# A change to a kernel

A Trainium2 kernel in raw Bass. Each change is traced through the code before it is run; then its result is given, and at the end why.

## The inputs

From the reference program:

~~~python
kernel_name = 'mk_gnn_ffn_d1_gnn_r8_c554b6'
~~~

The reference program's inputs, by name, type and shape:

~~~text
x: float32 [1250, 768]
src: int32 [20000]
dst: int32 [20000]
L0_gnn_Wsrc: float32 [2, 768, 768]
L0_gnn_bsrc: float32 [2, 768]
L0_gnn_Wdst: float32 [2, 768, 768]
L0_gnn_bdst: float32 [2, 768]
L0_gnn_attn: float32 [2, 8, 96]
L0_gnn_ln_w: float32 [2, 768]
L0_gnn_ln_b: float32 [2, 768]
L0_gnn_on_w: float32 [768]
L0_gnn_on_b: float32 [768]
L0_ffn_ln1_w: float32 [768]
L0_ffn_ln1_b: float32 [768]
L0_ffn_ln2_w: float32 [768]
L0_ffn_ln2_b: float32 [768]
L0_ffn_attn_qkv_w: float32 [768, 2304]
L0_ffn_attn_qkv_b: float32 [2304]
L0_ffn_attn_proj_w: float32 [768, 768]
L0_ffn_attn_proj_b: float32 [768]
L0_ffn_w_g: float32 [768, 8]
L0_ffn_exp_fc_w: float32 [8, 768, 3072]
L0_ffn_exp_fc_b: float32 [8, 1, 3072]
L0_ffn_exp_proj_w: float32 [8, 3072, 768]
L0_ffn_exp_proj_b: float32 [8, 1, 768]
~~~

## The kernel

This version passes the check below. Parts that the changes do not touch are left out, as marked.

~~~python
from contextlib import ExitStack
import concourse.bass as bass
from concourse import mybir
ALU = mybir.AluOpType
ACT = mybir.ActivationFunctionType
AX = mybir.AxisListType
F32 = mybir.dt.float32
F32R = mybir.dt.float32r
BF16 = mybir.dt.bfloat16
I32 = mybir.dt.int32
U32 = mybir.dt.uint32
N, D = 1250, 768
P, NT = 125, 10
KC = D // 128
# ... lines 15 to 21 stand in the diff
CH = 16
CE = E // CH
NH, HD = 12, 64
PAIRS = NH // 2
NX, F = 8, 4 * D
CAP = 390
SLOTS = NX * CAP
FG = 12
FJ = F // 128 // FG
ROWS = [(0, 128), (128, 128), (256, 128), (384, 6)]
# ... lines 32 to 36 left out
def past(t, n):
    return not isinstance(t, int) or t >= n
class Chain:
    def __init__(self, eng, sem, base=0):
        self.eng, self.sem, self.base, self.n = eng, sem, base, 0
    def do(self, ins):
        ins.then_inc(self.sem, 1)
        self.n += 1
    def wait(self):
        self.eng.wait_ge(self.sem, self.base + self.n)
# ... lines 47 to 49 left out
def laps(eng, n, body):
    body(0)
    with eng.Fori(1, n) as i:
        body(i)
def build(nc, a, out):
    with ExitStack() as top:
        def sb(name, shape, dt=F32, ctx=top):
            return ctx.enter_context(nc.sbuf_tensor(name, shape, dt))
        def ps(name, shape, ctx, dt=F32):
            return ctx.enter_context(nc.psum_tensor(name, shape, dt))
        live = []
        def sem(name):
            live.append(nc.alloc_semaphore(name=name))
            return live[-1]
# ... lines 64 to 73 left out
        hs_dram = dram("hs_dram", (N, DX))
        hd_dram = dram("hd_dram", (N, DX))
        logit_dram = dram("logit_dram", (GH, ETP * EP))
# ... lines 77 to 89 left out
        lanes = sb("lanes", [128, P], F32, edge)
        src_item = sb("src_item", [128, ITEMS], I32, edge)
        dst_idx = sb("dst_idx", [128, ETP], I32, edge)
        dst_rel = sb("dst_rel", [128, ITEMS], F32, edge)
# ... lines 94 to 98 left out
        def layer_norm(ch, source, dest, temps, w=None, b=None):
# ... lines 100 to 107 left out
            nc.vector.tensor_scalar(rstd[:, :], mv[:, :, 1], LN_EPS, None, ALU.add).then_inc(var_ready, 1)
# ... lines 109 to 124 left out
        def norm_temps(ctx, name):
            return (sb(f"{name}_stats", [P, NT, 12], F32, ctx), sb(f"{name}_mv", [P, NT, 2], F32, ctx),
                    sb(f"{name}_rstd", [P, NT], F32, ctx), sem(f"{name}_var_ready"), sem(f"{name}_std_ready"))
        def turn_pe(pe, source, bank, turned, taken):
            k = 0
            for c in range(KC):
                for t0, n in GROUPS:
                    if k >= len(bank):
                        pe.wait_ge(taken, k - len(bank) + 1)
                    for t in range(n):
                        ins = nc.tensor.transpose(bank[k % len(bank)][:, t * P:t * P + P],
                                                  source[:, t0 + t, c * 128:c * 128 + 128], ident[0:P, 0:P])
                    ins.then_inc(turned, 1)
                    k += 1
        def turn_act(act, dest, bank, turned, taken):
            k = 0
            for c in range(KC):
                for t0, n in GROUPS:
                    act.wait_ge(turned, k + 1)
                    nc.scalar.copy(dest[:, c, t0 * P:(t0 + n) * P], bank[k % len(bank)][:, 0:n * P]).then_inc(taken, 1)
                    k += 1
        TURNS = KC * len(GROUPS)
        with ExitStack() as ctx:
# ... lines 148 to 169 left out
            x_in, src_in, dst_in, dc_in = sem("x_in"), sem("src_in"), sem("dst_in"), sem("dc_in")
            padded, consts, iota_done = sem("padded"), sem("consts"), sem("iota_done")
            v0, src_turned, dst_turned = sem("v0"), sem("src_turned"), sem("dst_turned")
            floats, dst_f_ready, first_ready, below_ready, cut_ready = (
                sem("floats"), sem("dst_f_ready"), sem("first_ready"), sem("below_ready"), sem("cut_ready"))
            pair_ready, pair_out, pair_in, zeroed = sem("pair_ready"), sem("pair_out"), sem("pair_in"), sem("zeroed")
            full = ET - 1 - 128
            with nc.Block() as block:
                @block.sync
                def _(sp):
                    sp.dma_start(x[:, :, :], rows(a["x"])).then_inc(x_in, 16)
                    sp.wait_ge(padded, 2)
                    for name, ra, rb, s in (("src", rows_a, rows_b, src_in), ("dst", drows_a, drows_b, dst_in)):
                        v = a[name]
                        sp.dma_start(ra[:, :], v[0:128 * EP].rearrange("(t e) -> t e", e=EP)).then_inc(s, 16)
# ... lines 185 to 196 left out
                def _(act):
                    act.wait_ge(consts, 3)
                    act.dma_start(slot_in[0:SLOTS, :].rearrange("(p r) d -> p r d", p=120),
                                  zero[:, :].unsqueeze(1).to_broadcast([120, SLOTS // 120, D])).then_inc(zeroed, 16)
# ... lines 201 to 231 left out
                def _(dve):
# ... lines 233 to 275 left out
                    dve.wait_ge(dc_in, 16 * GH)
# ... lines 277 to 284 left out
                    dve.sem_inc(pair_ready, 1)
# ... lines 286 to 293 left out
        with nc.Fori(0, L) as l:
            with ExitStack() as ctx:
# ... lines 296 to 302 left out
                w_in, b_in, turned, taken = sem("w_in"), sem("b_in"), sem("turned"), sem("taken")
                lin_done, v1 = sem("lin_done"), sem("v1_")
                stored = [sem(f"stored{k}_") for k in range(2)]
                PER = 3
                with nc.Block() as block:
                    @block.sync
                    def _(sp):
# ... lines 310 to 312 left out
                        for k, name in enumerate(("bsrc", "bdst")):
                            sp.dma_start(bias[:, k, :], spread(a[f"L0_gnn_{name}"][bass.ds(l, 1)].rearrange("a d -> (a d)"), P)).then_inc(b_in, 16)
                        sp.dma_start(att[:, :], spread(a["L0_gnn_attn"][bass.ds(l, 1)].rearrange("a h d -> (a h d)"), P)
                                     ).then_inc(b_in, 16)
                        for t in range(NT):
                            for k, table in enumerate((hs_dram, hd_dram)):
                                sp.wait_ge(v1, PER * (2 * t + k + 1) + 1)
                                sp.dma_start(table[t * P:t * P + P, :], rowx[k][:, :]).then_inc(stored[k], 16)
# ... lines 321 to 323 left out
                    def _(pe):
# ... lines 325 to 327 left out
                        for m in range(2 * NT):
# ... lines 329 to 331 left out
                            for half in range(2):
                                for c in range(KC):
                                    ins = nc.tensor.matmul(bank[2 * (m % 4) + half][0:P, 0:384],
                                                           hT[:, c, t * P:t * P + P],
                                                           w[k][:, c, 384 * half:384 * half + 384],
                                                           start=(c == 0), stop=(c == KC - 1))
                            ins.then_inc(lin_done, 1)
# ... lines 339 to 342 left out
                    def _(dve):
                        ch = Chain(dve, v1)
                        dve.wait_ge(b_in, 48)
                        ch.link(nc.vector.tensor_scalar(att[:, :], att[:, :], SLOPE, None, ALU.mult))
                        for m in range(2 * NT):
                            t, k = m // 2, m % 2
                            r = rowx[k]
                            dve.wait_ge(lin_done, m + 1)
                            if t:
                                dve.wait_ge(stored[k], 16 * t)
                            nc.vector.tensor_tensor(r[:, 0:384], bank[2 * (m % 4)][0:P, 0:384], bias[:, k, 0:384],
                                                    ALU.add)
                            ch.link(nc.vector.tensor_tensor(r[:, 384:D], bank[2 * (m % 4) + 1][0:P, 0:384],
                                                            bias[:, k, 384:D], ALU.add))
                            ch.link(nc.vector.tensor_tensor(prod[:, :], r[:, 0:D], att[:, :], ALU.mult))
                            ch.link(nc.vector.tensor_reduce(r[:, D:DX], prod[:, :].rearrange("p (h d) -> p h d", h=GH),
# ... lines 359 to 395 stand in the diff
                        pool.wait_ge(mask0, 1)
                        nc.gpsimd.affine_select(out=a8[:, :, :], in_=a8[:, :, :], compare_op=ALU.is_ge, fill=0.0, base=0,
                                                pattern=[[128, KC], [-GD, GH]], channel_multiplier=1).then_inc(mask0, 1)
                        pool.wait_ge(mask0, 2)
                        nc.gpsimd.affine_select(out=a8[:, :, :], in_=a8[:, :, :], compare_op=ALU.is_ge, fill=0.0,
# ... lines 401 to 419 stand in the diff
                        dve.wait_ge(a_turned, 1)
                        nc.vector.tensor_copy(acol[:, :], ap_[:, 0:KC]).then_inc(v2, 1)
                        dve.wait_ge(v2, 1)
                        dve.wait_ge(mask0, 3)
# ... lines 424 to 442 stand in the diff
                        nc.tensor.transpose(ap_[:, 0:KC], arow[:, :], ident[0:KC, 0:KC]).then_inc(a_turned, 1)
                        pe.wait_ge(a8_ready, 1)
                        def turn(t, j):
                            pe.wait_ge(z_ready, t + 1)
                            if past(t, 2):
                                pe.wait_ge(relu_done, t - 1)
                            for c in range(KC):
                                ins = nc.tensor.transpose(zt[j % 2][:, c * 128:c * 128 + 128],
                                                          gs[:, j, c * 128:c * 128 + 128], ident[:, :])
# ... lines 452 to 460 stand in the diff
                            nc.tensor.matmul(at, gs[:, j, D:DX], ident[:, :], start=False, stop=True
                                             ).then_inc(l_done, 1)
                        def lap(i):
                            for j in range(R):
                                turn(R * i + j, j)
                                if j:
                                    logits(R * i + j - 1, i, j - 1)
                            logits(R * i + R - 1, i, R - 1)
                        laps(pe, LAPS, lap)
                    @block.scalar
                    def _(act):
                        def lap(i):
                            for j in range(R):
                                t = R * i + j
                                act.wait_ge(z_turned, t + 1)
                                if past(t, 2):
                                    act.wait_ge(l_done, t - 1)
                                nc.scalar.activation(rz[:, j % 2, 0:512], zt[j % 2][:, 0:512], ACT.Relu)
                                nc.scalar.activation(rz[:, j % 2, 512:D], zt[j % 2][:, 512:D], ACT.Relu
                                                     ).then_inc(relu_done, 1)
                        laps(act, LAPS, lap)
                end_stage()
            with ExitStack() as ctx:
# ... lines 484 to 493 left out
                lt_in, v3, ends_ready, ends_out, ends_in, tops_ready, tops_out, tops_in = (
                    sem(n) for n in ("lt_in", "v3_", "ends_ready", "ends_out", "ends_in", "tops_ready",
                                          "tops_out", "tops_in"))
                less_ready, ex_ready, ex_out, blank_ready = (
                    sem("less_ready"), sem("ex_ready"), sem("ex_out"), sem("blank_ready"))
                with nc.Block() as block:
                    @block.sync
                    def _(sp):
                        for g in range(GH):
                            sp.dma_start(lt[g * CH:g * CH + CH, :],
                                         logit_dram[g, 0:E].rearrange("(c e) -> c e", e=CE)).then_inc(lt_in, 16)
# ... lines 505 to 507 left out
                        sp.dma_start(ends8[:, :], pair_dram.rearrange("(h c) k -> h (c k)", h=GH)).then_inc(ends_in, 16)
                        sp.wait_ge(tops_ready, 1)
                        sp.dma_start(top_dram.rearrange("(h c) k -> h (c k)", h=GH), fwd8[:, :]).then_inc(tops_out, 16)
# ... lines 511 to 518 left out
                        sp.wait_ge(ex_out, 16 * (GH + 1))
# ... lines 520 to 524 left out
                    def _(dve):
                        ch = Chain(dve, v3)
                        nc.vector.memset(blank[:, :], 0.0).then_inc(blank_ready, 1)
                        dve.wait_ge(lt_in, 16 * GH)
                        ch.do(nc.vector.tensor_tensor_scan(fwd[:, :], change[:, 0:CE], lt[:, :], -BIG, ALU.add, ALU.max))
                        ch.do(nc.vector.tensor_tensor_scan(bwd[:, ::-1], change[:, CE:0:-1], lt[:, ::-1], -BIG,
                                                           ALU.add, ALU.max))
# ... lines 532 to 536 left out
                        dve.sem_inc(ends_ready, 1)
                        dve.wait_ge(ends_in, 16)
                        ch.do(nc.vector.tensor_tensor_scan(fwd8[:, :], change2[:, 0:2 * CH], ends8[:, :], -BIG,
                                                           ALU.add, ALU.max))
                        ch.do(nc.vector.tensor_tensor_scan(bwd8[:, ::-1], change2[:, 2 * CH:0:-1], ends8[:, ::-1], -BIG,
                                                           ALU.add, ALU.max))
                        ch.wait()
                        nc.vector.tensor_tensor(fwd8[:, :], fwd8[:, :], bwd8[:, :], ALU.max).then_inc(tops_ready, 1)
                        dve.wait_ge(tops_in, 16)
                        for k, e in enumerate((0, CE - 1)):
                            ch.link(nc.vector.tensor_scalar(pen[:, :], dstc[:, :], dstc[:, e:e + 1], -BIG,
                                                            ALU.not_equal, ALU.mult))
                            ch.link(nc.vector.scalar_tensor_tensor(out=fwd[:, :], in0=pen[:, :], scalar=tops[:, k:k + 1],
                                                                   in1=fwd[:, :], op0=ALU.add, op1=ALU.max))
                        ch.link(nc.vector.tensor_tensor(fwd[:, :], lt[:, :], fwd[:, :], ALU.subtract))
# ... lines 552 to 563 stand in the diff
                sinv = sb("sinv", [P, NT, GH], F32, ctx)
                neg = sb("neg", [P, 2, D], F32, ctx)
# ... lines 566 to 579 stand in the diff
                        sp.dma_start(lnw[:, :], spread(a["L0_gnn_ln_w"][bass.ds(l, 1)].rearrange("a d -> (a d)"), P)).then_inc(ln_in, 16)
                        sp.dma_start(lnb[:, :], spread(a["L0_gnn_ln_b"][bass.ds(l, 1)].rearrange("a d -> (a d)"), P)).then_inc(ln_in, 16)
                        for q in range(4):
                            if q >= 2:
                                sp.wait_ge(ex_turned, q - 1)
                            sp.dma_start(exr[:, q % 2, :], ex_dram[:, q * Q * EP:(q + 1) * Q * EP]
                                         ).then_inc(ex_in[q % 2], 16)
                    @block.gpsimd
                    def _(pool):
                        def lap(i):
                            for j in range(R):
                                t = R * i + j
# ... lines 592 to 627 stand in the diff
                        root(act, temps)
                    @block.vector
                    def _(dve):
                        ch = Chain(dve, v4)
                        ch.do(nc.vector.memset(acc[:, :, :], 0.0))
                        ch.do(nc.vector.memset(exT[:, ETP + NT - 1:, :], 0.0))
# ... lines 634 to 663 stand in the diff
                                weigh(t, i, j)
                                if past(t, 1):
                                    add(t - 1, (j - 1) % R)
                        laps(dve, LAPS, lap)
                        add(ITEMS - 1, R - 1)
                        dve.wait_ge(added, ITEMS)
                        ch = Chain(dve, v5)
                        ch.link(nc.vector.tensor_scalar(sinv[:, :, :], acc[:, :, D:DX], 1e-30, None, ALU.max))
                        ch.link(nc.vector.reciprocal(sinv[:, :, :], sinv[:, :, :]))
                        for t in range(NT):
                            o3 = acc[:, t, 0:D].rearrange("p (h d) -> p h d", h=GH)
                            ch.do(nc.vector.tensor_tensor(o3, o3, sinv[:, t, :].unsqueeze(2).to_broadcast([P, GH, GD]),
                                                          ALU.mult))
                        ch.wait()
                        def elu_tail(t):
                            dve.wait_ge(exp_done, t + 1)
                            ch.link(nc.vector.scalar_tensor_tensor(out=acc[:, t, 0:D], in0=acc[:, t, 0:D], scalar=0.0,
                                                                   in1=neg[:, t % 2, :], op0=ALU.max, op1=ALU.add))
                            ch.do(nc.vector.scalar_tensor_tensor(out=h[:, t, :], in0=acc[:, t, 0:D], scalar=-1.0,
                                                                 in1=h[:, t, :], op0=ALU.add, op1=ALU.add))
                        for t in range(NT):
                            nc.vector.tensor_scalar(neg[:, t % 2, :], acc[:, t, 0:D], 0.0, None, ALU.min
                                                    ).then_inc(neg_ready, 1)
# ... lines 687 to 694 left out
        with ExitStack() as ctx:
# ... lines 696 to 699 left out
            on_in, v6 = sem("on_in"), sem("v6")
# ... lines 701 to 719 left out
        with ExitStack() as ctx:
# ... lines 721 to 736 left out
            part = sb("part", [P, 2, 3], F32, ctx)
# ... lines 738 to 741 left out
            S = [ps(f"S{k}_", [128, 3, 512], ctx) for k in range(2)]
            O = [ps(f"O{k}_", [128, 512], ctx) for k in range(2)]
            banks = [S[k][:, b, :] for k in range(2) for b in range(3)]
            (ln1_in, v7, normed, turned, taken, brow_in, b_turned, b_taken, bv_in, masks, w_in, qk_done, v_done,
             qk_taken, v_taken, s_done, low_ready, p_ready, p_turned, pt_act, pt_dve, o_done, o_taken, v8) = (
                sem(n) for n in ("ln1_in", "v7", "t_normed", "t_turned", "t_taken", "brow_in", "b_turned",
# ... lines 748 to 757 left out
            with nc.Block() as block:
                @block.sync
                def _(sp):
# ... lines 761 to 765 left out
                    def lap(i):
                        if past(i, 1):
                            sp.wait_ge(v_done, 3 * i)
                        for k in range(3):
                            sp.dma_start(wp[:, :, k, :], qkv_w[:, :, k, bass.ds(i * 128, 128)]).then_inc(w_in, 16)
# ... lines 771 to 781 left out
                def _(pe):
# ... lines 783 to 797 left out
                    def lap(i):
                        pe.wait_ge(w_in, 48 * (i + 1))
                        for k in range(2):
                            for b, (s, m) in enumerate(CHUNKS):
                                for c in range(KC):
                                    ins = nc.tensor.matmul(S[k][:, b, 0:m], wp[:, c, k, :], tT[:, c, s:s + m],
                                                           start=(c == 0), stop=(c == KC - 1))
                            ins.then_inc(qk_done, 1)
                        pe.wait_ge(qk_taken, 6 * i + 3)
                        for b, (t0, m) in enumerate(GROUPS):
                            for t in range(m):
                                for c in range(KC):
                                    ins = nc.tensor.matmul(S[0][0:P, b, t * 128:t * 128 + 128],
                                                           tT[:, c, (t0 + t) * P:(t0 + t) * P + P], wp[:, c, 2, :],
                                                           start=(c == 0), stop=(c == KC - 1))
                            ins.then_inc(v_done, 1)
# ... lines 814 to 816 left out
                        for n in range(IT + 1):
# ... lines 818 to 822 left out
                            if n < IT:
                                pe.wait_ge(p_ready, IT * i + n + 1)
                                for b, m in groups(n):
                                    for t in range(m):
                                        ins = nc.tensor.transpose(
# ... lines 828 to 830 left out
                            if n >= 1:
# ... lines 832 to 837 left out
                                for t in range(qi + 1):
                                    ins = nc.tensor.matmul(O[m % 2][0:P, 0:HD],
# ... lines 840 to 845 left out
                def _(act):
# ... lines 847 to 849 left out
                    def lap(i):
                        for k, to in enumerate((qT, kT)):
                            act.wait_ge(qk_done, 2 * i + k + 1)
                            for b, (s, m) in enumerate(CHUNKS):
                                nc.scalar.activation(to[:, s:s + m], S[k][:, b, 0:m], ACT.Identity,
                                                     bias=bcol[:, bass.ds(i + k * KC, 1)]).then_inc(qk_taken, 1)
                        for n in range(IT + 1):
                            if n < IT:
                                act.wait_ge(low_ready, IT * i + n + 1)
                                if n >= 2 or past(i, 1):
                                    act.wait_ge(p_turned, IT * i + n - 1)
                                    act.wait_ge(pt_dve, IT * i + n - 1)
                                for b, m in groups(n):
                                    ins = nc.scalar.activation(prob[:, n % 2, 4 * b * P:(4 * b + m) * P],
                                                               S[n % 2][0:P, b, 0:m * P], ACT.Exp,
                                                               bias=low[:, n % 2:n % 2 + 1], scale=HD ** -0.5,
                                                               accum_out=part[:, n % 2, b:b + 1])
                                ins.then_inc(p_ready, 1)
                            if n >= 1:
                                m = n - 1
                                act.wait_ge(p_turned, IT * i + m + 1)
                                if m >= 2 or past(i, 1):
                                    act.wait_ge(o_done, IT * i + m - 1)
                                k = groups(m)[0][1] * P
                                nc.scalar.copy(pT[:, m % 2, 0, 0:k], S[m % 2][0:P, 0, 0:k]).then_inc(pt_act, 1)
                    laps(act, PAIRS, lap)
                @block.vector
                def _(dve):
# ... lines 878 to 884 left out
                    def lap(i):
# ... lines 886 to 926 left out
        with ExitStack() as ctx:
# ... lines 928 to 935 left out
            wo_in, b_in, turned, taken, done, v9 = (
                sem(n) for n in ("wo_in", "bo_in", "o_turned", "oT_taken", "proj_done", "v9"))
            with nc.Block() as block:
# ... lines 939 to 946 left out
                def _(pe):
# ... lines 948 to 950 left out
                    for t in range(NT):
                        if t >= 4:
                            pe.wait_ge(v9, 3 * (t - 4) + 1)
                        for k in range(2):
                            for c in range(KC):
                                ins = nc.tensor.matmul(bank[2 * (t % 4) + k][0:P, 0:384], oT[:, c, t * P:t * P + P],
# ... lines 957 to 978 left out
        with ExitStack() as ctx:
# ... lines 980 to 986 left out
            which = sb("which", [P, NT, NX], U32, ctx)
# ... lines 988 to 990 left out
            hot = sb("hot", [P, 2, NT, NX], F32, ctx)
# ... lines 992 to 1001 left out
            turned, taken, wg_in, made, lg_done, gap_ready, exp_done, hot_ready, counted, v10, slots_ready, sent = (
                sem(n) for n in ("u_turned", "uT_taken", "wg_in", "made", "lg_done", "gap_ready", "gap_exp",
                                 "hot_ready", "counted", "v10", "slots_ready", "sent"))
            with nc.Block() as block:
# ... lines 1006 to 1009 left out
                def _(pool):
# ... lines 1011 to 1019 left out
                    for k in range(2):
                        for t in range(NT):
                            b = k * NT + t
                            nc.gpsimd.indirect_dma_start(
                                out=slot_in, in_=o[:, t, :], in_offset=None,
                                out_offset=bass.IndirectOffsetOnAxis(ap=slot_write[:, b:b + 1], axis=0)
# ... lines 1026 to 1028 left out
                def _(pe):
# ... lines 1030 to 1032 left out
                    for t in range(NT):
                        for c in range(KC):
                            ins = nc.tensor.matmul(lg_p[0:P, t * NX:t * NX + NX], uT[:, c, t * P:t * P + P],
# ... lines 1036 to 1101 left out
        with ExitStack() as ctx:
# ... lines 1103 to 1145 left out
            with nc.Block() as block:
                @block.sync
                def _(sp):
# ... lines 1149 to 1153 left out
                    def lap(e):
                        for g in range(FG):
                            if g >= R or past(e, 1):
                                sp.wait_ge(wf_split, FG * e + g - R + 1)
                            sp.dma_start(wf[:, g % R, :, :], fc_w[:, bass.ds(e * KC, KC), g * FW:(g + 1) * FW]
                                         ).then_inc(wf_in[g % R], 16)
                            if g >= R or past(e, 1):
                                sp.wait_ge(wj_split, FG * e + g - R + 1)
                            sp.dma_start(wj[:, g % R, :, :], pj_w[:, bass.ds(e * TILES + g * FJ, FJ), :]
                                         ).then_inc(wj_in[g % R], 16)
# ... lines 1164 to 1189 left out
                def _(pe):
# ... lines 1191 to 1196 left out
                    def product(bank, weights, moving, start, stop):
                        for k, (p, q) in enumerate(((0, 0), (0, 1), (1, 0))):
                            ins = nc.tensor.matmul(bank, weights[p], moving[q], start=(start and k == 0),
                                                   stop=(stop and k == 2))
                        return ins
                    def turn_in(e, c, bank):
                        pe.wait_ge(xs_in, 32 * (e + 1))
                        for s0, n in ROWS:
                            ins = nc.tensor.transpose(bank[:, s0:s0 + n],
# ... lines 1206 to 1208 left out
                    def turn_out(i, bank):
                        s0, n = ROWS[i // 2]
                        for c in range(3):
                            ins = nc.tensor.transpose(bank[0:n, c * 128:c * 128 + 128],
                                                      yT[:, 3 * (i % 2) + c, s0:s0 + n], ident[:, :])
                        ins.then_inc(y_turned, 1)
                    def lap(e, last):
# ... lines 1216 to 1227 left out
                        def up(g):
                            pe.wait_ge(wf_split, FG * e + g + 1)
                            for j in range(FJ):
                                bank = claim()
                                for c in range(KC):
                                    ins = product(bank[:, 0:CAP],
# ... lines 1234 to 1236 left out
                        def down(g, turns):
# ... lines 1238 to 1241 left out
                            for j in range(FJ):
                                for c in range(KC):
                                    ins = product(accu[c][:, 0:CAP],
# ... lines 1245 to 1273 left out
                def _(act):
                    act.wait_ge(bias_taken, 3)
                    def lap(e, last):
                        def high_fc(g):
                            act.wait_ge(wf_in[g % R], 16 * (FG // R * e + g // R + 1))
                            if g >= 2 or past(e, 1):
                                act.wait_ge(up_done, TILES * e + (g - 1) * FJ)
                            nc.scalar.activation(wf_part[0][:, g % 2, :, :], wf[:, g % R, :, :], ACT.Copy
                                                 ).then_inc(wf_high, 1)
                        if not past(e, 1):
                            high_fc(0)
                        for g in range(FG):
                            if not (last and g == FG - 1):
                                high_fc(g + 1)
                            act.wait_ge(wj_in[g % R], 16 * (FG // R * e + g // R + 1))
                            if g >= 2 or past(e, 1):
                                act.wait_ge(pj_done, FG * e + g - 1)
                            nc.scalar.activation(wj_part[0][:, g % 2, :, :], wj[:, g % R, :, :], ACT.Copy
                                                 ).then_inc(wj_high, 1)
                            for j in range(FJ):
                                i = g * FJ + j
                                act.wait_ge(up_done, TILES * e + i + 1)
                                if i >= 2 or past(e, 1):
                                    act.wait_ge(hid_split, TILES * e + i - 1)
                                nc.scalar.activation(hid[:, i % 2, :], ring[i % 2][:, 0:CAP], ACT.Gelu,
                                                     bias=fb[:, bass.ds(e * TILES + i, 1)]).then_inc(up_taken, 1)
                    expert_laps(act, lap)
                @block.vector
                def _(dve):
# ... lines 1303 to 1324 left out
                    def lap(e, last):
                        def low_fc(g):
                            dve.wait_ge(wf_high, FG * e + g + 1)
                            low(wf_part[1][:, g % 2, :, :], wf[:, g % R, :, :], wf_part[0][:, g % 2, :, :]
                                ).then_inc(wf_split, 1)
                        if not past(e, 1):
                            low_fc(0)
                        for g in range(FG):
                            if not (last and g == FG - 1):
                                low_fc(g + 1)
                            dve.wait_ge(wj_high, FG * e + g + 1)
                            low(wj_part[1][:, g % 2, :, :], wj[:, g % R, :, :], wj_part[0][:, g % 2, :, :]
                                ).then_inc(wj_split, 1)
                            if g == 0 and past(e, 1):
                                take_sums(e - 1)
                            for j in range(FJ):
                                i = g * FJ + j
                                dve.wait_ge(up_taken, TILES * e + i + 1)
                                if j == 0 and (g >= 2 or past(e, 1)):
                                    dve.wait_ge(pj_done, FG * e + g - 1)
                                nc.vector.tensor_copy(hid_part[0][:, g % 2, j, :], hid[:, i % 2, :]
                                                      ).then_inc(hid_high, 1)
                                dve.wait_ge(hid_high, TILES * e + i + 1)
                                low(hid_part[1][:, g % 2, j, :], hid[:, i % 2, :], hid_part[0][:, g % 2, j, :]
                                    ).then_inc(hid_split, 1)
                            if g in (1, 2) and past(e, 1):
                                if g == 1 and past(e, 2):
                                    dve.wait_ge(stored, 32 * (e - 1))
                                for i in range((g - 1) * YU // 2, g * YU // 2):
                                    take_rows(e - 1, i)
                        if not last:
                            for c in range(KC):
                                split_slots(e + 1, c)
# ... lines 1358 to 1365 left out
        with ExitStack() as ctx:
            got_row = sb("got_row", [P, 4, 2, D], F32, ctx)
            got = [sem(f"got_row{k}") for k in range(4)]
            v11, summed, stored = sem("v11"), sem("out_summed"), sem("out_stored")
            with nc.Block() as block:
                @block.gpsimd
                def _(pool):
                    for t in range(NT):
                        if t >= 4:
                            pool.wait_ge(summed, t - 3)
                        for k in range(2):
                            nc.gpsimd.indirect_dma_start(
                                out=got_row[:, t % 4, k, :], out_offset=None, in_=slot_out,
                                in_offset=bass.IndirectOffsetOnAxis(
# ... lines 1380 to 1418 left out
~~~

## The check

Each version is built for the chip and then run in the instruction-level simulator with its race detector on. The run must end, and the outputs must be finite and agree with the reference within bounds. A version can fail by a data race, a semaphore race, a deadlock, NaN or inf, wrong values, a read of memory that it has not written, or a refusal by the build. The simulator fills memory that was never written with NaN and refuses most reads of bytes that still belong to an earlier tile.

## Change 1, to the kernel above

~~~diff
--- before.py
+++ after.py
@@ -15,7 +15,7 @@
 E, EP = 20000, 128
 ET = -(-E // EP)
 ETP = 160
-ITEMS = 172
+ITEMS = 174
 GH, GD = 8, D // 8
 DX = D + GH
 L = 2
@@ -359,37 +359,42 @@
                                                             AX.X, ALU.add))
                 end_stage()
             with ExitStack() as ctx:
-                R = 4
+                R = 8
+                HALF = R // 2
                 LAPS = ETP // R
                 gs = sb("gs", [128, R, DX], F32, ctx)
                 gd = sb("gd", [128, R, DX], F32, ctx)
-                cur = sb("cur", [128, R, 2], I32, ctx)
+                cur = sb("cur", [128, 2, R], I32, ctx)
                 rz = sb("rz", [128, 2, D], F32, ctx)
                 acol = sb("acol", [128, KC], F32, ctx)
                 arow = sb("arow", [KC, 128], F32, ctx)
                 a8 = sb("a8", [128, KC, GH], F32, ctx)
-                lg = sb("lg", [GH, R * EP], F32, ctx)
+                lg = sb("lg", [GH, 2, HALF * EP], F32, ctx)
                 zt = [ps(f"zt{k}_", [128, 1024], ctx) for k in range(2)]
-                lp = ps("lp", [128, 512], ctx)
+                lp = [ps(f"lp{k}_", [128, HALF * EP], ctx) for k in range(2)]
                 ap_ = ps("ap_", [128, 512], ctx)
                 a_in, a_turned, mask0, a8_ready, v2 = (sem("a_in"), sem("a_turned"), sem("mask0_"),
                                                        sem("a8_ready"), sem("v2_"))
                 picked, handed = sem("picked"), sem("handed")
                 got = [sem(f"got{k}_") for k in range(R)]
-                z_ready, z_turned, relu_done, l_done, l_taken, l_out = (
-                    sem("z_ready"), sem("z_turned"), sem("relu_done"), sem("l_done"),
-                    sem("l_taken"), sem("l_out"))
+                z_ready, z_turned, relu_done, l_done, l_taken = (
+                    sem("z_ready"), sem("z_turned"), sem("relu_done"), sem("l_done"), sem("l_taken"))
+                l_out = [sem(f"l_out{half}_") for half in range(2)]
                 with nc.Block() as block:
                     @block.sync
                     def _(sp):
                         sp.dma_start(arow[:, :], a["L0_gnn_attn"][bass.ds(l, 1)].rearrange("a h d -> (a h d)")
                                      .rearrange("(c p) -> c p", p=128)).then_inc(a_in, 16)
-                        sp.sem_inc(l_out, 16)
+                        for half in range(2):
+                            sp.sem_inc(l_out[half], 16)
                         def lap(i):
-                            sp.wait_ge(l_taken, i + 1)
-                            sp.dma_start(logit_dram[:, bass.ds(i * (R * EP), R * EP)], lg[:, :]).then_inc(l_out, 16)
+                            for half in range(2):
+                                sp.wait_ge(l_taken, 2 * i + half + 1)
+                                sp.dma_start(logit_dram[:, bass.ds(i * (R * EP) + half * (HALF * EP), HALF * EP)],
+                                             lg[:, half, :]).then_inc(l_out[half], 16)
                         laps(sp, LAPS, lap)
-                        sp.wait_ge(l_out, 16 * (LAPS + 1))
+                        for half in range(2):
+                            sp.wait_ge(l_out[half], 16 * (LAPS + 1))
                     @block.gpsimd
                     def _(pool):
                         nc.gpsimd.memset(a8[:, :, :], 1.0 - SLOPE).then_inc(mask0, 1)
@@ -401,19 +406,23 @@
                                                 base=GD - 1, pattern=[[-128, KC], [GD, GH]], channel_multiplier=-1
                                                 ).then_inc(mask0, 1)
                         def lap(i):
-                            for j in range(R):
-                                t = R * i + j
-                                if past(t, R):
-                                    pool.wait_ge(l_done, t - R + 1)
-                                nc.gpsimd.tensor_copy(cur[:, j, 0:1], src_item[:, bass.ds(t, 1)]).then_inc(picked, 1)
-                                nc.gpsimd.tensor_copy(cur[:, j, 1:2], dst_idx[:, bass.ds(t, 1)]).then_inc(picked, 1)
-                                pool.wait_ge(picked, 2 * t + 2)
-                                pool.sem_inc(handed, 1)
-                                for k, (g, table) in enumerate(((gs, hs_dram), (gd, hd_dram))):
-                                    nc.gpsimd.indirect_dma_start(
-                                        out=g[:, j, :], out_offset=None, in_=table,
-                                        in_offset=bass.IndirectOffsetOnAxis(ap=cur[:, j, k:k + 1], axis=0)
-                                    ).then_inc(got[j], 16)
+                            for half in range(2):
+                                t0 = R * i + half * HALF
+                                if past(i, 1):
+                                    pool.wait_ge(z_ready, t0 - R + HALF)
+                                at = slice(half * HALF, half * HALF + HALF)
+                                nc.gpsimd.tensor_copy(cur[:, 0, at], src_item[:, bass.ds(t0, HALF)]).then_inc(picked, 1)
+                                nc.gpsimd.tensor_copy(cur[:, 1, at], dst_idx[:, bass.ds(t0, HALF)]).then_inc(picked, 1)
+                                pool.wait_ge(picked, 4 * i + 2 * half + 2)
+                                for j in range(half * HALF, half * HALF + HALF):
+                                    if past(i, 1):
+                                        pool.wait_ge(l_done, R * i + j - R + 1)
+                                    pool.sem_inc(handed, 1)
+                                    for k, (g, table) in enumerate(((gs, hs_dram), (gd, hd_dram))):
+                                        nc.gpsimd.indirect_dma_start(
+                                            out=g[:, j, :], out_offset=None, in_=table,
+                                            in_offset=bass.IndirectOffsetOnAxis(ap=cur[:, k, j:j + 1], axis=0)
+                                        ).then_inc(got[j], 16)
                         laps(pool, LAPS, lap)
                     @block.vector
                     def _(dve):
@@ -424,19 +433,21 @@
                         nc.vector.tensor_tensor(a8[:, :, :], a8[:, :, :],
                                                 acol[:, :].unsqueeze(2).to_broadcast([128, KC, GH]), ALU.mult
                                                 ).then_inc(a8_ready, 1)
-                        def take(laps_done):
-                            dve.wait_ge(l_done, R * laps_done)
-                            dve.wait_ge(l_out, 16 * laps_done)
-                            nc.vector.tensor_copy(lg[:, :], lp[0:GH, 0:R * EP]).then_inc(l_taken, 1)
+                        def take(i, half):
+                            dve.wait_ge(l_done, R * i + (half + 1) * HALF)
+                            dve.wait_ge(l_out[half], 16 * (i + 1))
+                            nc.vector.tensor_copy(lg[:, half, :], lp[half][0:GH, :]).then_inc(l_taken, 1)
                         def lap(i):
                             for j in range(R):
                                 dve.wait_ge(got[j], 32 * (i + 1))
                                 nc.vector.tensor_tensor(gs[:, j, :], gs[:, j, :], gd[:, j, :], ALU.add
                                                         ).then_inc(z_ready, 1)
-                                if j == 1 and past(i, 1):
-                                    take(i)
+                                if j == 2 and past(i, 1):
+                                    take(i - 1, 1)
+                                if j == 2 + HALF:
+                                    take(i, 0)
                         laps(dve, LAPS, lap)
-                        take(LAPS)
+                        take(LAPS - 1, 1)
                     @block.tensor
                     def _(pe):
                         pe.wait_ge(a_in, 16)
@@ -452,9 +463,9 @@
                             ins.then_inc(z_turned, 1)
                         def logits(t, i, j):
                             pe.wait_ge(relu_done, t + 1)
-                            if j == 0 and past(i, 1):
-                                pe.wait_ge(l_taken, i)
-                            at = lp[0:GH, j * EP:j * EP + EP]
+                            if j % HALF == 0 and past(i, 1):
+                                pe.wait_ge(l_taken, 2 * i + j // HALF - 1)
+                            at = lp[j // HALF][0:GH, j % HALF * EP:j % HALF * EP + EP]
                             for c in range(KC):
                                 nc.tensor.matmul(at, a8[:, c, :], rz[:, j % 2, c * 128:c * 128 + 128],
                                                  start=(c == 0), stop=False)
@@ -552,12 +563,15 @@
                         dve.sem_inc(less_ready, 1)
                 end_stage()
             with ExitStack() as ctx:
-                R = 4
+                R = 6
                 LAPS = ITEMS // R
+                ACT_HEADS = 2
+                DVE_HEADS = GH - ACT_HEADS
                 Q = ETP // 4
                 acc = sb("acc", [P, NT, DX], F32, ctx)
                 gr = sb("gr", [128, R, DX], F32, ctx)
                 cur = sb("curb", [128, R], I32, ctx)
+                rel = sb("rel", [128, R], F32, ctx)
                 oh = sb("oh", [128, R, P], F32, ctx)
                 exr = sb("exr", [GH, 2, Q * EP], F32, ctx)
                 exT = sb("exT", [128, ITEMS, GH], F32, ctx)
@@ -566,14 +580,17 @@
                 lnw = sb("lnw", [P, D], F32, ctx)
                 lnb = sb("lnb", [P, D], F32, ctx)
                 temps = norm_temps(ctx, "lng")
-                sums = [ps(f"sums{k}_", [128, 2, 512], ctx) for k in range(R)]
+                SUMS = R // 2
+                sums = [ps(f"sums{k}_", [128, 2, 512], ctx) for k in range(SUMS)]
+                turned_ex = [sums[0][:, 0, :], sums[0][:, 1, :], sums[1][:, 0, :], sums[1][:, 1, :]]
                 ex_in = [sem(f"ex_in{k}_") for k in range(2)]
                 ln_in, ex_turned, ex_taken, v4, v5 = (sem(n) for n in ("ln_in", "ex_turned", "ex_taken", "v4_",
                                                                             "v5_"))
                 picked, handed = sem("picked2_"), sem("handed2_")
                 got = [sem(f"got2{k}_") for k in range(R)]
-                weighed, summed, added, neg_ready, exp_done = (
-                    sem(n) for n in ("weighed", "summed", "added", "neg_ready", "exp_done"))
+                weighed, weighed_act, hot, summed, added, neg_ready, exp_done, exT_ready = (
+                    sem(n) for n in ("weighed", "weighed_act", "hot_item", "summed", "added", "neg_ready", "exp_done",
+                                     "exT_ready"))
                 with nc.Block() as block:
                     @block.sync
                     def _(sp):
@@ -592,36 +609,54 @@
                                 if past(t, R):
                                     pool.wait_ge(summed, t - R + 1)
                                 nc.gpsimd.tensor_copy(cur[:, j:j + 1], src_item[:, bass.ds(t, 1)]).then_inc(picked, 1)
-                                pool.wait_ge(picked, t + 1)
+                                nc.gpsimd.tensor_copy(rel[:, j:j + 1], dst_rel[:, bass.ds(t, 1)]).then_inc(picked, 1)
+                                pool.wait_ge(picked, 2 * t + 2)
                                 pool.sem_inc(handed, 1)
                                 nc.gpsimd.indirect_dma_start(
                                     out=gr[:, j, :], out_offset=None, in_=hs_dram,
                                     in_offset=bass.IndirectOffsetOnAxis(ap=cur[:, j:j + 1], axis=0)
                                 ).then_inc(got[j], 16)
+                                nc.gpsimd.tensor_scalar(oh[:, j, :], lanes[:, :], rel[:, j:j + 1], None,
+                                                        ALU.is_equal).then_inc(hot, 1)
                         laps(pool, LAPS, lap)
                     @block.tensor
                     def _(pe):
                         for q in range(4):
                             pe.wait_ge(ex_in[q % 2], 16 * (q // 2 + 1))
                             for t in range(Q):
-                                ins = nc.tensor.transpose(sums[q][:, 0, t * GH:t * GH + GH],
+                                ins = nc.tensor.transpose(turned_ex[q][:, t * GH:t * GH + GH],
                                                           exr[:, q % 2, t * EP:t * EP + EP], ident[0:GH, 0:GH])
                             ins.then_inc(ex_turned, 1)
                         pe.wait_ge(ex_taken, 4)
                         def lap(i):
                             for j in range(R):
                                 t = R * i + j
-                                pe.wait_ge(weighed, 3 * t + 3)
-                                if past(t, R):
-                                    pe.wait_ge(added, t - R + 1)
+                                pe.wait_ge(weighed, t + 1)
+                                pe.wait_ge(weighed_act, t + 1)
+                                pe.wait_ge(hot, t + 1)
+                                if past(t, SUMS):
+                                    pe.wait_ge(added, t - SUMS + 1)
                                 for k in range(2):
-                                    ins = nc.tensor.matmul(sums[j][0:P, k, 0:DX // 2], oh[:, j, :],
+                                    ins = nc.tensor.matmul(sums[j % SUMS][0:P, k, 0:DX // 2], oh[:, j, :],
                                                            gr[:, j, k * (DX // 2):(k + 1) * (DX // 2)],
                                                            start=True, stop=True)
                                 ins.then_inc(summed, 1)
                         laps(pe, LAPS, lap)
                     @block.scalar
                     def _(act):
+                        act.wait_ge(exT_ready, 1)
+                        def lap(i):
+                            for j in range(R):
+                                t = R * i + j
+                                act.wait_ge(got[j], 16 * (i + 1))
+                                for g in range(DVE_HEADS, GH):
+                                    part = gr[:, j, g * GD:(g + 1) * GD]
+                                    nc.scalar.activation(part, part, ACT.Copy,
+                                                         scale=exT[:, bass.ds(t, 1), g:g + 1]
+                                                         .rearrange("p a h -> p (a h)"))
+                                nc.scalar.copy(gr[:, j, D:DX], exT[:, bass.ds(t, 1), :].rearrange("p a h -> p (a h)")
+                                               ).then_inc(weighed_act, 1)
+                        laps(act, LAPS, lap)
                         for t in range(NT):
                             act.wait_ge(neg_ready, t + 1)
                             nc.scalar.activation(neg[:, t % 2, :], neg[:, t % 2, :], ACT.Exp).then_inc(exp_done, 1)
@@ -634,30 +669,28 @@
                         for q in range(4):
                             dve.wait_ge(ex_turned, q + 1)
                             nc.vector.tensor_copy(exT[:, q * Q:(q + 1) * Q, :],
-                                                  sums[q][:, 0, 0:Q * GH].rearrange("p (t h) -> p t h", h=GH)
+                                                  turned_ex[q][:, 0:Q * GH].rearrange("p (t h) -> p t h", h=GH)
                                                   ).then_inc(ex_taken, 1)
                         dve.wait_ge(ex_taken, 4)
                         for k in range(NT - 1):
                             t = nc.vector.value_load(cut_tile[0:1, k:k + 1], min_val=0, max_val=ETP - 1)
                             ch.do(nc.vector.tensor_copy(exT[:, ETP + k:ETP + k + 1, :], exT[:, bass.ds(t, 1), :]))
                         ch.wait()
+                        dve.sem_inc(exT_ready, 1)
                         def weigh(t, i, j):
-                            e = exT[:, bass.ds(t, 1), :]
+                            e = exT[:, bass.ds(t, 1), 0:DVE_HEADS]
                             dve.wait_ge(got[j], 16 * (i + 1))
-                            g3 = gr[:, j, 0:D].rearrange("p (h d) -> p h d", h=GH)
+                            g3 = gr[:, j, 0:DVE_HEADS * GD].rearrange("p (h d) -> p h d", h=DVE_HEADS)
                             nc.vector.tensor_tensor(
-                                g3, g3, e.rearrange("p a h -> p h a").to_broadcast([128, GH, GD]), ALU.mult
+                                g3, g3, e.rearrange("p a h -> p h a").to_broadcast([128, DVE_HEADS, GD]), ALU.mult
                             ).then_inc(weighed, 1)
-                            nc.vector.tensor_copy(gr[:, j, D:DX], e.rearrange("p a h -> p (a h)")).then_inc(weighed, 1)
-                            nc.vector.tensor_scalar(oh[:, j, :], lanes[:, :], dst_rel[:, bass.ds(t, 1)], None,
-                                                    ALU.is_equal).then_inc(weighed, 1)
                         def add(t, j):
                             w = nc.vector.value_load(win[0:1, bass.ds(t, 1)], min_val=0, max_val=NT - 1)
                             dve.wait_ge(summed, t + 1)
                             if past(t, 1):
                                 dve.wait_ge(added, t)
                             to = acc[:, bass.ds(w, 1), :].rearrange("p a (k n) -> p (a k) n", k=2)
-                            nc.vector.tensor_tensor(to, to, sums[j][0:P, :, 0:DX // 2], ALU.add).then_inc(added, 1)
+                            nc.vector.tensor_tensor(to, to, sums[j % SUMS][0:P, :, 0:DX // 2], ALU.add).then_inc(added, 1)
                         def lap(i):
                             for j in range(R):
                                 t = R * i + j
~~~

### Trace

1. The diff, hunk by hunk.
 - `ITEMS` goes from 172 to 174, which changes every table sized by it.
 - Logit stage: `R` is 8, `HALF` 4, `LAPS` 20. `gs` and `gd` have 8 slots. `cur` is `[128, 2, R]`, `lg` is `[GH, 2, 512]`, `lp` becomes two PSUM tensors and `l_out` two semaphores.
 - The sync queue stores logits per half. The Pool queue picks indices four at a time and waits on `z_ready` and `l_done`. The Vector queue runs `take(i, half)`, and the Tensor queue's `logits` picks a bank by half.
 - Sum stage: `R` is 6, `LAPS` 29. A new `rel` appears, `sums` has three tensors for six slots, and `turned_ex` names four of their banks. `weighed_act`, `hot` and `exT_ready` are new.
 - One-hot rows move to Pool. Heads 6 and 7 and the denominators move to Scalar.

2. Sizes. 160/8 = 20 and 174/6 = 29, both exact. The logit stage's PSUM is `zt` 4 banks, `lp` 2 and `ap_` 1, so 7 of 8. The sum stage's `sums` takes 3·2 = 6. In SBUF the logit stage holds `gs` and `gd` at 24832 bytes each, `rz` 6144 and `lg` 4096, about 60 KB. The printed sum-stage tensors are `acc` 31040, `gr` 18624, `exr` 40960, `exT` 5568, `oh` 3000, `neg` 6144 and the norm weights 6144, near 112 KB, about 7 KB above before. With `h`, `x` and the edge tables, which are live too, that is still under the roughly 208 KiB the Trainium skill's SBUF page gives.

3. Can `cur` be overwritten while a gather still reads it? In lap 1, half 0, t0 = 8 and the wait is `z_ready` ≥ 4. The Vector add for item 3 follows `dve.wait_ge(got[j], 32 * (i + 1))`, so the gathers of items 0 to 3 have landed. Half 1 has t0 = 12 and waits for 8. In lap 19 the waits are 148 and 152. The picks count 2 per half, so 4i+2half+2 gives 2, 4, 6, 8 and ends at 80. That closes the index slots.

4. Can `gs` be refilled early? Slot j in lap i waits for `l_done` ≥ 8(i-1)+j+1, the last matmul on item t-8, which itself reads `gs[:, j, D:DX]`. That matmul follows the transpose, which follows `z_ready`, so the reads of `gd` are done as well. `got[j]` holds one pair of gathers at a time.

5. Take counts. The takes run (0,0), (0,1), (1,0), and so on, so take (i, half) is number 2i+half+1, which is what sync waits for. The Tensor queue before j = 0 waits for 2i-1, which is take (i-1, 0). Before j = 4 it waits for 2i, which is take (i-1, 1). The wait `l_done` ≥ 8i+4(half+1) gives 4, 8, 12, and 160 at the end. `l_out[half]` starts at 16 and must reach 16(i+1), so the store of lap i-1 has landed before `lg[:, half]` is rewritten. The final wait of 16·21 matches 20 stores plus the first increment.

6. Does the Vector queue's earlier take close a cycle? In lap 0 at j = 6 it waits for `l_done` ≥ 4. Logits of item 3 follow turn(4), which needs `z_ready` 5, and 7 is reached. In lap 1 at j = 2 it waits for 8. Item 7's logits end the Tensor queue's lap 0, need no take in lap 0, and Pool's lap 1 gathers 0 to 2 need only `l_done` 1 to 3. Tensor's j = 4 of lap 1 needs take 2, done at j = 2. No cycle forms.

7. Banks. Vector reads `lp[1]` while Tensor may write `lp[0]`, and the reverse. The skill's PSUM page makes the danger one of shared bank and quadrant; here each half is 512 fp32, exactly its own bank. Each group in a bank ends before the next `start`, which clears bits and keeps data. Store columns i·1024+half·512 cover 0 to 20479, the width of `logit_dram`.

8. The exT turn. `turned_ex[q]` covers four separate banks and each takes 40·8 = 320 columns. The Tensor queue waits for `ex_taken` ≥ 4 before the first sum matmul, so the aliasing with `sums[0]` and `sums[1]` is closed.

9. Three sums for six slots. Item t writes `sums[j % 3]`, and since 6 is a multiple of 3 that is t mod 3. The wait is `added` ≥ t-2, so item 3 waits for item 0's add. `add(t - 1, (j - 1) % R)` at j = 0 gives 5 and 5 % 3 = 2, right for items 5, 11 and so on. The last is item 173, 173 mod 3 = 2. Vector adds item t-3 in its iteration t-2, before anything that needs item t, so there is no deadlock.

10. Pool's one-hot. `rel` is copied, `picked` ≥ 2t+2 is met, then `tensor_scalar` reads it from SBUF; `lanes` and `rel` are both F32. Reuse of `rel`, `oh` and `cur` waits for `summed` ≥ t-5, and that matmul waited for `hot`, `weighed` and `weighed_act` of the same item. The gather behind `cur` was waited for on `got[j]`.

11. Scalar's share. Vector writes columns 0 to 575. Scalar writes 576 to 767 in two pieces and 768 to 775, so none overlap. Both wait for `got[j]` ≥ 16(i+1). Only the last copy increments; the skill's PSUM page calls the Scalar queue strict FIFO, and the `rz` pair is signalled the same way. `exT` is complete for Scalar: `ch.wait()` covers both memsets and nine copies, and `ex_taken` was waited for, then `exT_ready` rises.

12. Is the scale operand legal? The skill's ScalarE page allows a `[128,1]` pointer scale, and `ACT.Copy` is a plain function there. The view `exT[:, bass.ds(t, 1), g:g+1]` merges two dims of size 1 whose strides are 8 and 1. Whether the builder's merge accepts that is not printed. Nothing printed refuses it, and some risk of a refusal remains.

13. Padding items 169 to 173. `exT[:, ETP + NT - 1:, :]` is zeroed through 173. The fills of `src_item`, `dst_rel` and `win` are in lines left out. They already served items 169 to 171, and the diff does not touch them.

14. Weighing. No printed wait is short and no cycle was found. The riskiest new access is the reuse of `sums` by six slots, closed by `pe.wait_ge(added, t - SUMS + 1)`, with Scalar's writes to `gr` closed by `weighed_act`. The leftover doubts are the size-1 merge for the scale and the unseen fills. The forecast is a pass.

Verdict before the run: it passes the check (chance of passing: 84 in 100).

### Result

The version passed the check.

## Why change 1 passed

A near version failed with a semaphore race:

~~~text
SemaphoreRace: DVE (I-1376) waits for semaphore $120 l_out >= 32, which can be met by SP (I-1095) (incremented it to 32) and also by SP (I-1097) (incremented it to 48): on hardware the wait may pass after either.
~~~

From that version to this one (the hunks that bear on the fault; 3 others are left out):

~~~diff
--- before.py
+++ after.py
@@ -378,7 +378,7 @@
                 picked, handed = sem("picked"), sem("handed")
                 got = [sem(f"got{k}_") for k in range(R)]
-                z_ready, z_turned, relu_done, l_done, l_taken, l_out = (
-                    sem("z_ready"), sem("z_turned"), sem("relu_done"), sem("l_done"),
-                    sem("l_taken"), sem("l_out"))
+                z_ready, z_turned, relu_done, l_done, l_taken = (
+                    sem("z_ready"), sem("z_turned"), sem("relu_done"), sem("l_done"), sem("l_taken"))
+                l_out = [sem(f"l_out{half}_") for half in range(2)]
                 with nc.Block() as block:
                     @block.sync
@@ -386,12 +386,14 @@
                         sp.dma_start(arow[:, :], a["L0_gnn_attn"][bass.ds(l, 1)].rearrange("a h d -> (a h d)")
                                      .rearrange("(c p) -> c p", p=128)).then_inc(a_in, 16)
-                        sp.sem_inc(l_out, 16)
+                        for half in range(2):
+                            sp.sem_inc(l_out[half], 16)
                         def lap(i):
                             for half in range(2):
                                 sp.wait_ge(l_taken, 2 * i + half + 1)
                                 sp.dma_start(logit_dram[:, bass.ds(i * (R * EP) + half * (HALF * EP), HALF * EP)],
-                                             lg[:, half, :]).then_inc(l_out, 16)
+                                             lg[:, half, :]).then_inc(l_out[half], 16)
                         laps(sp, LAPS, lap)
-                        sp.wait_ge(l_out, 16 * (2 * LAPS + 1))
+                        for half in range(2):
+                            sp.wait_ge(l_out[half], 16 * (LAPS + 1))
                     @block.gpsimd
                     def _(pool):
@@ -432,7 +434,7 @@
                                                 acol[:, :].unsqueeze(2).to_broadcast([128, KC, GH]), ALU.mult
                                                 ).then_inc(a8_ready, 1)
-                        def take(done, half):
-                            dve.wait_ge(l_done, HALF * done)
-                            dve.wait_ge(l_out, 16 * (done - 1))
+                        def take(i, half):
+                            dve.wait_ge(l_done, R * i + (half + 1) * HALF)
+                            dve.wait_ge(l_out[half], 16 * (i + 1))
                             nc.vector.tensor_copy(lg[:, half, :], lp[half][0:GH, :]).then_inc(l_taken, 1)
                         def lap(i):
@@ -442,9 +444,9 @@
                                                         ).then_inc(z_ready, 1)
                                 if j == 2 and past(i, 1):
-                                    take(2 * i, 1)
+                                    take(i - 1, 1)
                                 if j == 2 + HALF:
-                                    take(2 * i + 1, 0)
+                                    take(i, 0)
                         laps(dve, LAPS, lap)
-                        take(2 * LAPS, 1)
+                        take(LAPS - 1, 1)
                     @block.tensor
                     def _(pe):
~~~

The easiest place to break is the reuse of `lg[:, half, :]`. Sync issues the half 0 and half 1 stores of a lap without waiting for either, so both can be in flight.

The near version counted both on one `l_out`, starting at 16. Its `take(3, 0)` waited `16 * (done - 1)` = 32, meant for lap 0's half 0 store. The message says that wait can be met by the SP increment to 32 or to 48; I-1095 and I-1097 are likely those two stores. Passing on the half 1 store would let the copy overwrite a buffer still being read.

The deciding rule is in the message. The skill's DMA page agrees: completion is not FIFO per issuing engine, and each in-flight slot needs its own semaphore.

Here `dve.wait_ge(l_out[half], 16 * (i + 1))` counts one half's stores. Store i of a half is issued only after `l_taken` reaches 2i + half + 1, so after take (i, half), which already waited for that half's previous store. Only one store per semaphore is in flight, so 16(i+1) has one meaning. The end wait of 336 equals the first 16 plus 20 stores.

The sum stage rests on `pe.wait_ge(added, t - SUMS + 1)` for the three `sums` tensors and on `weighed_act` for Scalar's columns.

On a chip. No chip run of this version is shown, and a pass in the simulator leaves that open.

The trace in hindsight. The forecast was right. Step 5 decided it: it followed `l_out[half]` from 16 to 16·21 and tied each rewrite of `lg[:, half]` to the landed store of the same half. It did not remark that a shared counter would leave the two stores indistinguishable, though its counts cover that risk. Steps 3, 4 and 9 close the index, gather and `sums` reuse with correct values. Step 12 left the size-1 merge of the scale view as a guess; the pass shows that the build accepts it. Step 13 rested on left-out fills of `src_item`, `dst_rel` and `win`; the pass shows that they serve all 174 items in this test.

To carry over. When one staging buffer is split into halves whose DMA stores can be in flight together, check that each half's reuse wait counts that half's completion, and that every increment of that semaphore which the wait does not count is ordered after the wait or after the increments that it counts.
